# A change to a kernel

A Trainium2 kernel in Tile for eight cores. Each change is traced through the code before it is run; then its result is given, and at the end why.

## The inputs

From the reference program:

~~~python
kernel_name = 'mk_adaln_ffn_d1_seqx_r4_00b0e8'
~~~

The reference program's inputs, by name, type and shape, before any split over the cores:

~~~text
x: bfloat16 [32, 64, 1024]
cond_128: bfloat16 [32, 128]
fside_S_0: bfloat16 [64]
L0_cond_weight: bfloat16 [64, 16, 9]
L0_cond_c_weight: bfloat16 [64, 128]
L0_ffn_W: bfloat16 [1024, 1024]
L0_ffn_b: bfloat16 [1024]
L0_ffn_A: bfloat16 [4, 8, 1024]
L0_ffn_Bm: bfloat16 [4, 1024, 8]
L0_ffn_Wr: bfloat16 [4, 1024]
~~~

## The kernel

This version passes the check below.

~~~python
import numpy as np
import ml_dtypes
import concourse.bass as bass
from concourse import mybir
from concourse.libnrt import (
    PhysicalAddress,
    get_dma_mask_from_physical,
    logical_to_physical_core_id,
)
BF = mybir.dt.bfloat16
F32 = mybir.dt.float32
ACTF = mybir.ActivationFunctionType
ALU = mybir.AluOpType
AX = mybir.AxisListType
POOL = mybir.EngineType.Pool
SP = mybir.EngineType.SP
L = 1024
LB = 1032
GROUPS = [list(range(8))]
NARM = 256
CW = 256
def input_shard_spec():
    pair = ("core_a", "core_b")
    every = ("core_a", "core_b", "hbm")
    return {
        "x": (pair, None, None),
        "cond_128": (every, None),
        "L0_ffn_W": ("hbm", None),
        "L0_ffn_b": ("hbm",),
        "L0_ffn_Bm": (None, "hbm", None),
    }
def route(arm, rank):
    dst = logical_to_physical_core_id(
        arm.logical - arm.logical % 8 + rank, arm.node_id_4, trn_type="TRN2")
    pa = PhysicalAddress.from_phys(dst)
    return dict(pid=pa.pnc, routing_id=pa.rid,
                dma_engine_mask=get_dma_mask_from_physical(arm.pa.phys, dst))
def kernel(tc, ins, outs):
    with tc.manual_schedule():
        build(tc, ins, outs)
def build(tc, ins, outs):
    nc = tc.nc
    x, cond, side = ins["x"], ins["cond_128"], ins["fside_S_0"]
    cw, ccw = ins["L0_cond_weight"], ins["L0_cond_c_weight"]
    W, b, A, Bm, Wr = (ins["L0_ffn_" + k] for k in ("W", "b", "A", "Bm", "Wr"))
    out = outs[0]
    consts = np.zeros((128, 160), dtype=np.float32)
    consts[:, :128] = np.eye(128)
    for p in range(128):
        g = p // 16 % 2
        consts[p, 128 + 16 * g:144 + 16 * g] = 1.0
    ctab = nc.inline_tensor(consts.astype(ml_dtypes.bfloat16), name="ctab")
    with tc.tile_pool(name="sb", bufs=1) as sb, \
            tc.tile_pool(name="ps", bufs=1, space=bass.MemoryType.PSUM) as ps:
        cst = sb.tile([128, 160], BF, name="cst")
        wn = sb.tile([64, 144], BF, name="wn")
        xs = [sb.tile([128, 2, LB], BF, name=f"xs{t}") for t in range(2)]
        xr = [sb.tile([128, 2, 512], BF, name=f"xr{s}") for s in range(2)]
        sm = sb.tile([128, 128], BF, name="sm")
        srow = sb.tile([128, 64], BF, name="srow")
        ones = sb.tile([128, 128], BF, name="ones")
        ga_n = sb.tile([36, L], BF, name="ga_n")
        b_n = sb.tile([128, 4, 4, 8], BF, name="b_n")
        b_p = sb.tile([128, 4, 4, 8], BF, name="b_p")
        bt = sb.tile([128, 512], BF, name="bt")
        wnat = [sb.tile([128, L], BF, name=f"wnat{i}") for i in range(4)]
        WT = sb.tile([128, 8, 36 + 512], BF, name="WT")
        wz = sb.tile([128, 256], BF, name="wz")
        wdup = sb.tile([64, 11, 2, 16], BF, name="wdup")
        mk32 = sb.tile([128, 2], F32, name="mk32")
        prp = [sb.tile([128, 128], BF, name=f"prp{i}") for i in range(4)]
        yT = [sb.tile([128, 8, 2, 2, 32], BF, name=f"yT{t}") for t in range(2)]
        yS = [sb.tile([128, 8, 128], BF, name=f"yS{t}") for t in range(2)]
        recv = [sb.tile([128, 8, CW], BF, name=f"rv{k}") for k in range(8)]
        nc.scalar.dma_start(out=wn[:], in_=cw.rearrange("o c k -> o (c k)"))
        nc.scalar.preload_act_table(ACTF.Exp)
        nc.gpsimd.dma_start(out=cst[:], in_=ctab[:, :])
        for t in range(2):
            flat = xs[t][:].rearrange("p n l -> p (n l)")
            for lo, hi in ((0, 4), (1027, LB + 4), (LB + 1027, 2 * LB)):
                nc.vector.memset(flat[:, lo:hi], 0.0)
        nc.vector.memset(wz[:], 0.0)
        nc.vector.memset(sm[:], 0.0)
        nc.vector.memset(srow[:], 0.0)
        nc.gpsimd.dma_start(out=sm[0:64, :], in_=ccw[:, :])
        nc.gpsimd.dma_start(out=sm[64:68, :], in_=cond[:, :])
        nc.vector.memset(ones[:], 1.0)
        nc.vector.memset(wdup[:, 0], 0.0)
        nc.vector.memset(wdup[:, 10], 0.0)
        nc.vector.memset(bt[:], 0.0)
        for i in range(4):
            nc.vector.memset(prp[i][:, 32:128], 0.0)
            nc.vector.memset(prp[i][:, 32:33], 1.0)
        def load_w(eng, i):
            eng.dma_start(out=wnat[i][:], in_=W[i * 128:(i + 1) * 128, :])
        def load_r(eng, h, s):
            g = h ^ s
            eng.dma_start(
                out=xr[s][:],
                in_=x[4 * g:4 * g + 4, :, h * 512:(h + 1) * 512]
                .rearrange("(t n) c l -> (n c) t l", t=2))
        def load_x(h, t, n, gp):
            src = x[4 * h + 2 * t + n, gp * 32:gp * 32 + 32, :]
            nc.sync.dma_start(
                out=xs[t][gp * 64:gp * 64 + 64, n, 4:1027],
                in_=bass.AP(tensor=src.tensor, offset=src.offset,
                            ap=[[1, 2], [L, 32], [1, L - 1]]))
        for arm in tc.SwitchCoreId([SP], n=NARM):
            h = arm.logical % 2
            for n in range(2):
                for gp in range(2):
                    load_x(h, 0, n, gp)
            nc.sync.dma_start(out=ga_n[32:36, :], in_=Wr[:, :])
            load_w(nc.sync, 0)
            load_w(nc.sync, 1)
            load_w(nc.sync, 2)
            load_w(nc.sync, 3)
        nc.gpsimd.dma_start(out=srow[0:1, :], in_=side.rearrange("(a c) -> a c", a=1))
        nc.gpsimd.dma_start(out=ga_n[0:32, :], in_=A.rearrange("e r i -> (e r) i"))
        nc.gpsimd.dma_start(out=b_n[:], in_=Bm.rearrange("e (p j) r -> p e j r", j=4))
        with tc.collective(
            replica_groups=GROUPS, sems=12,
            shared_outs=[t_[:] for t_ in (*yS, *recv)],
        ) as cc:
            nc.gpsimd.dma_start(out=bt[32:33, :], in_=b.rearrange("(a c) -> a c", a=1))
            ident = cst[:, 0:128]
            misc = ps.tile([128, 512], F32, name="misc")
            def warm(n):
                for i in range(n):
                    nc.tensor.matmul(misc[:, 256:512], wz[:, 0:128], wz[:], start=True, stop=True)
            warm(10)
            wv = wn[:].rearrange("o (c k) -> o k c", k=9)
            nc.vector.tensor_copy(wdup[:, 1:10, 0, :], wv)
            nc.scalar.copy(wdup[:, 1:10, 1, :], wv)
            nc.vector.tensor_copy(mk32[:], cst[:, 128:160:16])
            pw = [ps.tile([128, 5, 32], F32, name=f"pw{i}", tag="bank", bufs=7) for i in range(2)]
            for d in range(10):
                for gp in range(2):
                    nc.tensor.matmul(
                        pw[d % 2][gp * 64:gp * 64 + 64, d // 2, :],
                        wdup[:, d:d + 2].rearrange("o s g c -> o (s g c)"),
                        cst[0:64, gp * 32:gp * 32 + 32], start=True, stop=True)
            t2 = sb.tile([128, 6, 4, 32], BF, name="t2")
            def toeplitz(r):
                m0 = r // 2
                src = pw[1 - r % 2]
                dst = t2[:, m0:m0 + 5, r, :]
                if r % 2 == 0:
                    nc.vector.tensor_tensor(
                        out=dst, in0=src[:],
                        in1=cst[:, 128:160].unsqueeze(1).to_broadcast([128, 5, 32]), op=ALU.mult)
                else:
                    for g in range(2):
                        nc.scalar.activation(
                            dst[:, :, 16 * g:16 * g + 16], src[:, :, 16 * g:16 * g + 16],
                            ACTF.Copy, scale=mk32[:, g:g + 1])
            smT = sb.tile([128, 68], BF, name="smT")
            beta = sb.tile([128, 4, 2, 32], F32, name="beta")
            def context():
                pm = ps.tile([128, 128], BF, name="pm", tag="bank", bufs=7)
                nc.tensor.transpose(pm[:], sm[:], ident)
                nc.vector.tensor_copy(smT[:], pm[:, 0:68])
            def bias():
                pb = ps.tile([128, 4, 64], F32, name="pb", tag="bank", bufs=7)
                nc.tensor.matmul(
                    pb[:], ones[:], srow[:].unsqueeze(1).to_broadcast([128, 4, 64]),
                    start=True, stop=False, skip_group_check=True)
                for n in range(4):
                    nc.tensor.matmul(
                        pb[:, n, :], smT[:, 64 + n:65 + n].to_broadcast([128, 128]), smT[:, 0:64],
                        start=False, stop=True, skip_group_check=True)
                nc.vector.tensor_copy(beta[:].rearrange("p n g c -> p n (g c)"), pb[:])
            prT = [sb.tile([128, 128], BF, name=f"prT{i}") for i in range(4)]
            def conv_half(t, hh):
                pc = [ps.tile([128, 4, 2, 32], F32, name=f"pc{gp}", tag="bank", bufs=7)
                      for gp in range(2)]
                for n in range(2):
                    for m in (1, 2, 3, 4, 0, 5):
                        for gp in range(2):
                            r0, r1 = (0, 2) if m == 0 else (2, 4) if m == 5 else (0, 4)
                            o = 512 * hh + 2 * m
                            nc.tensor.matmul(
                                pc[gp][:, r0:r1, n, :],
                                xs[t][gp * 64:gp * 64 + 64, n, o:o + 509:4],
                                t2[gp * 64:gp * 64 + 64, m, r0:r1, :],
                                start=(m == 1), stop=(m == 5), skip_group_check=True)
                return pc
            def conv_evac(t, hh, pc):
                for gp in range(2):
                    nc.vector.tensor_tensor(
                        out=yT[t][:, 4 * hh:4 * hh + 4, :, gp, :], in0=pc[gp][:],
                        in1=beta[:, 2 * t:2 * t + 2, gp, :].unsqueeze(1)
                        .to_broadcast([128, 4, 2, 32]),
                        op=ALU.add)
            def pos(kt):
                o = 512 * (kt // 4) + kt % 4
                return slice(o, o + 509, 4)
            def wtrans(ot):
                halves = []
                for i in range(2):
                    pt = ps.tile([128, 4, 128], BF, name="ptw", tag="bank", bufs=7)
                    for kt in range(4):
                        nc.tensor.transpose(pt[:, kt, :], wnat[ot][:, pos(4 * i + kt)], ident)
                    halves.append(pt)
                return halves
            def wmove(ot, engine):
                pt = ps.tile([128, 8, 128], BF, name="ptw", tag="bank", bufs=7)
                for kt in range(8):
                    nc.tensor.transpose(pt[:, kt, :], wnat[ot][:, pos(kt)], ident)
                dst = WT[:, :, 36 + 128 * ot:164 + 128 * ot]
                if engine is nc.scalar:
                    nc.scalar.copy(dst, pt[:])
                else:
                    nc.vector.tensor_copy(dst, pt[:])
            def wcopy(ot, i, pt, engine):
                dst = WT[:, 4 * i:4 * i + 4, 36 + 128 * ot:164 + 128 * ot]
                if engine is nc.scalar:
                    nc.scalar.copy(dst, pt[:])
                else:
                    nc.vector.tensor_copy(dst, pt[:])
            def router_weights():
                pg = ps.tile([128, 8, 36], BF, name="pga", tag="bank", bufs=7)
                for kt in range(8):
                    nc.tensor.transpose(pg[:, kt, :], ga_n[:, pos(kt)], cst[0:36, 0:36])
                nc.scalar.copy(WT[:, :, 0:36], pg[:])
            def lora_transpose():
                nc.scalar.copy(b_p[:], b_n[:].rearrange("p e j r -> p j e r"))
                pbt = ps.tile([128, 128], BF, name="pbt", tag="bank", bufs=7)
                nc.tensor.transpose(pbt[:], b_p[:].rearrange("p j e r -> p (j e r)"), ident)
                return pbt
            def lora_copy(pbt):
                btv = bt[0:32, :].rearrange("k (p j) -> k j p", j=4)
                for j in range(4):
                    nc.scalar.activation(btv[:, j], pbt[32 * j:32 * j + 32, :], ACTF.Copy, scale=2.0)
            def ycol(tl, kt):
                t = tl // 2
                return yS[t][:, kt, :] if tl % 2 else yT[t][:, kt].rearrange("p n g c -> p (n g c)")
            def logits(tl):
                pg = misc[:, 36 * tl:36 * tl + 36]
                for kt in range(8):
                    nc.tensor.matmul(
                        pg, ycol(tl, kt), WT[:, kt, 0:36], start=(kt == 0), stop=(kt == 7))
                return pg
            def gates(tl, pg):
                nmx = sb.tile([128, 1], F32, name=f"nmx{tl}")
                nc.vector.tensor_reduce(
                    out=nmx[:], in_=pg[:, 32:36], axis=AX.X, op=ALU.max, negate=True)
                ex = sb.tile([128, 4], F32, name=f"ex{tl}")
                sme = sb.tile([128, 1], F32, name=f"sme{tl}")
                nc.scalar.activation(ex[:], pg[:, 32:36], ACTF.Exp, bias=nmx[:], accum_out=sme[:])
                return ex, sme
            def gates_end(tl, pg, ex, sme):
                rs = sb.tile([128, 1], F32, name=f"rs{tl}")
                nc.vector.reciprocal(rs[:], sme[:])
                nc.vector.scalar_tensor_tensor(
                    out=prp[tl][:, 0:32].rearrange("p (e r) -> p e r", e=4),
                    in0=pg[:, 0:32].rearrange("p (e r) -> p e r", e=4), scalar=rs[:],
                    in1=ex[:].unsqueeze(2).to_broadcast([128, 4, 8]), op0=ALU.mult, op1=ALU.mult)
            def ptrans(tl, copy=nc.vector.tensor_copy):
                ppt = ps.tile([128, 128], BF, name="ppt", tag="bank", bufs=7)
                nc.tensor.transpose(ppt[:], prp[tl][:], ident)
                copy(prT[tl][:], ppt[:])
            acc = {}
            def base(k, between={}, with_logits=False):
                tl, c = k % 4, k // 4
                g = 36 if with_logits else 0
                po = ps.tile([128, g + CW], F32, name="po", tag="bank", bufs=7)
                for kt in range(8):
                    if kt in between:
                        between[kt]()
                    nc.tensor.matmul(
                        po[:], ycol(tl, kt), WT[:, kt, 36 + c * CW - g:36 + (c + 1) * CW],
                        start=(kt == 0), stop=False, skip_group_check=True)
                acc[k] = po[:, g:g + CW]
                return po[:, 0:36]
            def fin(k):
                tl, c = k % 4, k // 4
                po = acc.pop(k)
                sl = slice(c * CW, (c + 1) * CW)
                nc.tensor.matmul(po, prT[tl][:], bt[:, sl], start=False, stop=True,
                                 skip_group_check=True)
                nc.vector.tensor_tensor(
                    out=recv[k][:, 0, :], in0=po, in1=xr[tl % 2][:, tl // 2, sl], op=ALU.add)
            ov = out.rearrange("(p g t n) c l -> (n c) p g t l", g=2, t=2, n=2)
            def store(k, p0, p1):
                tl, c = k % 4, k // 4
                for h in range(2):
                    o = h * 512 + c * CW
                    nc.sync.dma_start(
                        out=ov[:, p0:p1, h ^ (tl % 2), tl // 2, o:o + CW],
                        in_=recv[k][:, 2 * p0 + h:2 * p1:2, :])
            late = {0: 10, 7: 11}
            def gather(arm, k):
                rank = arm.logical % 8
                if rank:
                    cc.remote_dma(
                        recv[k][:, rank, :], recv[k][:, 0, :],
                        remote_sem=cc.sems[late[k] if k in late and rank >= 4 else 2 + k],
                        **route(arm, 0))
                elif k in late:
                    cc.wait_inc(cc.sems[2 + k], 48, acquire=[recv[k][:, 1:4, :]])
                    store(k, 0, 2)
                    cc.wait_inc(cc.sems[late[k]], 32, acquire=[recv[k][:, 4:8, :]])
                    store(k, 2, 4)
                else:
                    cc.wait_inc(cc.sems[2 + k], 80, acquire=[recv[k][:, 1:8, :]])
                    store(k, 0, 4)
            def swap(arm, t):
                cc.remote_dma(
                    yS[t][:], yT[t][:].rearrange("p k n g c -> p k (n g c)"),
                    remote_sem=cc.sems[t], **route(arm, arm.logical % 8 ^ 1))
            def exchange_0(ks):
                for arm in tc.SwitchCoreId([POOL, SP], n=NARM):
                    rank = arm.logical % 8
                    if rank == 0:
                        cc.wait_entry_barrier(synchronizes=[])
                    swap(arm, 0)
                    for k in ks:
                        gather(arm, k)
                cc.wait_inc(cc.sems[0], 16, acquire=[yS[0][:]])
            def exchange_1(ks):
                for arm in tc.SwitchCoreId([POOL, SP], n=NARM):
                    gather(arm, ks[0])
                    swap(arm, 1)
                    for k in ks[1:]:
                        gather(arm, k)
                cc.wait_inc(cc.sems[1], 16, acquire=[yS[1][:]])
            def exchange_2(ks):
                for arm in tc.SwitchCoreId([POOL, SP], n=NARM):
                    for k in ks:
                        gather(arm, k)
            def chain(tl, pg):
                gates_end(tl, pg, *gates(tl, pg))
            warm(1)
            toeplitz(0)
            toeplitz(1)
            toeplitz(3)
            context()
            toeplitz(2)
            warm(2)
            bias()
            conv_evac(0, 0, conv_half(0, 0))
            router_weights()
            conv_evac(0, 1, conv_half(0, 1))
            nc.vector.memset(xr[0][:, :, 0:1], 0.0)
            for arm in tc.SwitchCoreId([SP], n=NARM):
                h = arm.logical % 2
                load_r(nc.sync, h, 0)
                for n in range(2):
                    for gp in range(2):
                        load_x(h, 1, n, gp)
                load_r(nc.sync, h, 1)
            w0 = wtrans(0)
            pbt = lora_transpose()
            wcopy(0, 0, w0[0], nc.scalar)
            wcopy(0, 1, w0[1], nc.vector)
            w1 = wtrans(1)
            wcopy(1, 0, w1[0], nc.scalar)
            pg = logits(0)
            wcopy(1, 1, w1[1], nc.vector)
            g = gates(0, pg)
            wmove(2, nc.scalar)
            lora_copy(pbt)
            gates_end(0, pg, *g)
            wmove(3, nc.vector)
            base(0, {7: lambda: ptrans(0)})
            base(4, {2: lambda: fin(0)})
            fin(4)
            exchange_0([0, 4])
            pg = base(1, with_logits=True)
            gates_end(1, pg, *gates(1, pg))
            conv_evac(1, 0, conv_half(1, 0))
            pc = conv_half(1, 1)
            conv_evac(1, 1, pc)
            ptrans(1, nc.scalar.copy)
            base(5, {4: lambda: fin(1)})
            pg = logits(2)
            g = gates(2, pg)
            fin(5)
            gates_end(2, pg, *g)
            exchange_1([1, 5])
            base(2)
            base(6, {0: lambda: ptrans(2), 3: lambda: fin(2)})
            pg = logits(3)
            g = gates(3, pg)
            fin(6)
            gates_end(3, pg, *g)
            base(3)
            base(7, {0: lambda: ptrans(3), 3: lambda: fin(3)})
            fin(7)
            exchange_2([2, 6, 3, 7])
~~~

## The check

Each version is built for the chip and then run in the instruction-level simulator with its race detector on. The run must end, and the outputs must be finite and agree with the reference within bounds. A version can fail by a data race, a semaphore race, a deadlock, NaN or inf, wrong values, a read of memory that it has not written, or a refusal by the build. The simulator fills memory that was never written with NaN and refuses most reads of bytes that still belong to an earlier tile. Tile gives a tile its slot at its first write; tiles of one tag take their slots in the order in which the code first writes them, while other ready work may be reordered; a deadlock over slots is found when the kernel is built. The race detector takes semaphore waits and drains, with what follows from them, as order. Queue order serves between TensorE's matmuls and transposes, except in the row-tile case below; on another engine it does not order a compute instruction's write after an earlier compute instruction's read, whatever the distance. It also counts as data races, when nothing orders them, two engines on one PSUM bank and 32-partition quadrant, reads included; two matmuls from different row tiles of one tiling mode into one bank and quadrant; and two Pool instructions in which different Q7 cores both read or both write the same 16 partitions, the cores being counted from each operand's start partition. A wait on an engine's compute instruction covers its earlier compute instructions. Most reads of SBUF or PSUM bytes last written under another tensor's name are refused, padding included.

## Change 1, to the kernel above

~~~diff
--- before.py
+++ after.py
@@ -14,6 +14,7 @@
 AX = mybir.AxisListType
 POOL = mybir.EngineType.Pool
 SP = mybir.EngineType.SP
+ACT = mybir.EngineType.Activation
 L = 1024
 LB = 1032
 GROUPS = [list(range(8))]
@@ -44,15 +45,11 @@
     cw, ccw = ins["L0_cond_weight"], ins["L0_cond_c_weight"]
     W, b, A, Bm, Wr = (ins["L0_ffn_" + k] for k in ("W", "b", "A", "Bm", "Wr"))
     out = outs[0]
-    consts = np.zeros((128, 160), dtype=np.float32)
-    consts[:, :128] = np.eye(128)
-    for p in range(128):
-        g = p // 16 % 2
-        consts[p, 128 + 16 * g:144 + 16 * g] = 1.0
+    consts = np.eye(128, dtype=np.float32)
     ctab = nc.inline_tensor(consts.astype(ml_dtypes.bfloat16), name="ctab")
     with tc.tile_pool(name="sb", bufs=1) as sb, \
             tc.tile_pool(name="ps", bufs=1, space=bass.MemoryType.PSUM) as ps:
-        cst = sb.tile([128, 160], BF, name="cst")
+        cst = sb.tile([128, 128], BF, name="cst")
         wn = sb.tile([64, 144], BF, name="wn")
         xs = [sb.tile([128, 2, LB], BF, name=f"xs{t}") for t in range(2)]
         xr = [sb.tile([128, 2, 512], BF, name=f"xr{s}") for s in range(2)]
@@ -66,8 +63,7 @@
         wnat = [sb.tile([128, L], BF, name=f"wnat{i}") for i in range(4)]
         WT = sb.tile([128, 8, 36 + 512], BF, name="WT")
         wz = sb.tile([128, 256], BF, name="wz")
-        wdup = sb.tile([64, 11, 2, 16], BF, name="wdup")
-        mk32 = sb.tile([128, 2], F32, name="mk32")
+        wd = sb.tile([64, 11, 16], BF, name="wd")
         prp = [sb.tile([128, 128], BF, name=f"prp{i}") for i in range(4)]
         yT = [sb.tile([128, 8, 2, 2, 32], BF, name=f"yT{t}") for t in range(2)]
         yS = [sb.tile([128, 8, 128], BF, name=f"yS{t}") for t in range(2)]
@@ -85,8 +81,7 @@
         nc.gpsimd.dma_start(out=sm[0:64, :], in_=ccw[:, :])
         nc.gpsimd.dma_start(out=sm[64:68, :], in_=cond[:, :])
         nc.vector.memset(ones[:], 1.0)
-        nc.vector.memset(wdup[:, 0], 0.0)
-        nc.vector.memset(wdup[:, 10], 0.0)
+        nc.vector.memset(wd[:, 0:11:10], 0.0)
         nc.vector.memset(bt[:], 0.0)
         for i in range(4):
             nc.vector.memset(prp[i][:, 32:128], 0.0)
@@ -99,17 +94,18 @@
                 out=xr[s][:],
                 in_=x[4 * g:4 * g + 4, :, h * 512:(h + 1) * 512]
                 .rearrange("(t n) c l -> (n c) t l", t=2))
-        def load_x(h, t, n, gp):
-            src = x[4 * h + 2 * t + n, gp * 32:gp * 32 + 32, :]
-            nc.sync.dma_start(
-                out=xs[t][gp * 64:gp * 64 + 64, n, 4:1027],
+        def load_x(eng, h, t, n, q):
+            src = x[4 * h + 2 * t + n, 16 * q:16 * q + 16, :]
+            eng.dma_start(
+                out=xs[t][32 * q:32 * q + 32, n, 4:1027],
                 in_=bass.AP(tensor=src.tensor, offset=src.offset,
-                            ap=[[1, 2], [L, 32], [1, L - 1]]))
-        for arm in tc.SwitchCoreId([SP], n=NARM):
+                            ap=[[1, 2], [L, 16], [1, L - 1]]))
+        for arm in tc.SwitchCoreId([SP, ACT], n=NARM):
             h = arm.logical % 2
             for n in range(2):
-                for gp in range(2):
-                    load_x(h, 0, n, gp)
+                for q in range(2):
+                    load_x(nc.sync, h, 0, n, q)
+                    load_x(nc.scalar, h, 0, n, 2 + q)
             nc.sync.dma_start(out=ga_n[32:36, :], in_=Wr[:, :])
             load_w(nc.sync, 0)
             load_w(nc.sync, 1)
@@ -129,33 +125,24 @@
                 for i in range(n):
                     nc.tensor.matmul(misc[:, 256:512], wz[:, 0:128], wz[:], start=True, stop=True)
             warm(10)
-            wv = wn[:].rearrange("o (c k) -> o k c", k=9)
-            nc.vector.tensor_copy(wdup[:, 1:10, 0, :], wv)
-            nc.scalar.copy(wdup[:, 1:10, 1, :], wv)
-            nc.vector.tensor_copy(mk32[:], cst[:, 128:160:16])
-            pw = [ps.tile([128, 5, 32], F32, name=f"pw{i}", tag="bank", bufs=7) for i in range(2)]
+            nc.vector.tensor_copy(wd[:, 1:10], wn[:].rearrange("o (c k) -> o k c", k=9))
+            pw = [ps.tile([128, 5, 16], F32, name=f"pw{i}", tag="bank", bufs=7) for i in range(2)]
             for d in range(10):
-                for gp in range(2):
-                    nc.tensor.matmul(
-                        pw[d % 2][gp * 64:gp * 64 + 64, d // 2, :],
-                        wdup[:, d:d + 2].rearrange("o s g c -> o (s g c)"),
-                        cst[0:64, gp * 32:gp * 32 + 32], start=True, stop=True)
-            t2 = sb.tile([128, 6, 4, 32], BF, name="t2")
+                for q in range(4):
+                    nc.tensor.matmul(
+                        pw[d % 2][32 * q:32 * q + 32, d // 2, :],
+                        wd[:, d:d + 2].rearrange("o s c -> o (s c)"),
+                        cst[0:64, 16 * q:16 * q + 16], start=True, stop=True)
+            t2 = sb.tile([128, 6, 4, 16], BF, name="t2")
             def toeplitz(r):
                 m0 = r // 2
-                src = pw[1 - r % 2]
                 dst = t2[:, m0:m0 + 5, r, :]
                 if r % 2 == 0:
-                    nc.vector.tensor_tensor(
-                        out=dst, in0=src[:],
-                        in1=cst[:, 128:160].unsqueeze(1).to_broadcast([128, 5, 32]), op=ALU.mult)
+                    nc.vector.tensor_copy(dst, pw[1][:])
                 else:
-                    for g in range(2):
-                        nc.scalar.activation(
-                            dst[:, :, 16 * g:16 * g + 16], src[:, :, 16 * g:16 * g + 16],
-                            ACTF.Copy, scale=mk32[:, g:g + 1])
+                    nc.scalar.copy(dst, pw[0][:])
             smT = sb.tile([128, 68], BF, name="smT")
-            beta = sb.tile([128, 4, 2, 32], F32, name="beta")
+            beta = sb.tile([128, 4, 64], BF, name="beta")
             def context():
                 pm = ps.tile([128, 128], BF, name="pm", tag="bank", bufs=7)
                 nc.tensor.transpose(pm[:], sm[:], ident)
@@ -169,29 +156,34 @@
                     nc.tensor.matmul(
                         pb[:, n, :], smT[:, 64 + n:65 + n].to_broadcast([128, 128]), smT[:, 0:64],
                         start=False, stop=True, skip_group_check=True)
-                nc.vector.tensor_copy(beta[:].rearrange("p n g c -> p n (g c)"), pb[:])
+                nc.vector.tensor_scalar_mul(beta[:], pb[:], 1.0 / 32)
             prT = [sb.tile([128, 128], BF, name=f"prT{i}") for i in range(4)]
             def conv_half(t, hh):
-                pc = [ps.tile([128, 4, 2, 32], F32, name=f"pc{gp}", tag="bank", bufs=7)
-                      for gp in range(2)]
+                pc = [ps.tile([128, 4, 2, 16], F32, name=f"pc{q}", tag="bank", bufs=7)
+                      for q in range(4)]
+                for q in range(4):
+                    row = slice(32 * q, 32 * q + 32)
+                    nc.tensor.matmul(
+                        pc[q][:], ones[row, :],
+                        beta[row, 2 * t:2 * t + 2, 16 * q:16 * q + 16].unsqueeze(1)
+                        .to_broadcast([32, 4, 2, 16]),
+                        start=True, stop=False, skip_group_check=True)
                 for n in range(2):
                     for m in (1, 2, 3, 4, 0, 5):
-                        for gp in range(2):
+                        for q in range(4):
+                            row = slice(32 * q, 32 * q + 32)
                             r0, r1 = (0, 2) if m == 0 else (2, 4) if m == 5 else (0, 4)
                             o = 512 * hh + 2 * m
                             nc.tensor.matmul(
-                                pc[gp][:, r0:r1, n, :],
-                                xs[t][gp * 64:gp * 64 + 64, n, o:o + 509:4],
-                                t2[gp * 64:gp * 64 + 64, m, r0:r1, :],
-                                start=(m == 1), stop=(m == 5), skip_group_check=True)
+                                pc[q][:, r0:r1, n, :], xs[t][row, n, o:o + 509:4],
+                                t2[row, m, r0:r1, :],
+                                start=False, stop=(m == 5), skip_group_check=True)
                 return pc
             def conv_evac(t, hh, pc):
-                for gp in range(2):
-                    nc.vector.tensor_tensor(
-                        out=yT[t][:, 4 * hh:4 * hh + 4, :, gp, :], in0=pc[gp][:],
-                        in1=beta[:, 2 * t:2 * t + 2, gp, :].unsqueeze(1)
-                        .to_broadcast([128, 4, 2, 32]),
-                        op=ALU.add)
+                for q in range(4):
+                    copy = nc.scalar.copy if q % 2 else nc.vector.tensor_copy
+                    g = 16 * (q % 2)
+                    copy(yT[t][:, 4 * hh:4 * hh + 4, :, q // 2, g:g + 16], pc[q][:])
             def pos(kt):
                 o = 512 * (kt // 4) + kt % 4
                 return slice(o, o + 509, 4)
@@ -257,22 +249,23 @@
                     in0=pg[:, 0:32].rearrange("p (e r) -> p e r", e=4), scalar=rs[:],
                     in1=ex[:].unsqueeze(2).to_broadcast([128, 4, 8]), op0=ALU.mult, op1=ALU.mult)
             def ptrans(tl, copy=nc.vector.tensor_copy):
-                ppt = ps.tile([128, 128], BF, name="ppt", tag="bank", bufs=7)
-                nc.tensor.transpose(ppt[:], prp[tl][:], ident)
-                copy(prT[tl][:], ppt[:])
+                ppt = misc[:, 192:256].bitcast(BF)
+                nc.tensor.transpose(ppt, prp[tl][:], ident)
+                copy(prT[tl][:], ppt)
             acc = {}
-            def base(k, between={}, with_logits=False):
+            def base(k, between={}, split=False):
                 tl, c = k % 4, k // 4
-                g = 36 if with_logits else 0
-                po = ps.tile([128, g + CW], F32, name="po", tag="bank", bufs=7)
-                for kt in range(8):
-                    if kt in between:
-                        between[kt]()
-                    nc.tensor.matmul(
-                        po[:], ycol(tl, kt), WT[:, kt, 36 + c * CW - g:36 + (c + 1) * CW],
-                        start=(kt == 0), stop=False, skip_group_check=True)
-                acc[k] = po[:, g:g + CW]
-                return po[:, 0:36]
+                po = ps.tile([128, CW], F32, name="po", tag="bank", bufs=7)
+                w = CW // 2 if split else CW
+                for i in range(8 * CW // w):
+                    if i in between:
+                        between[i]()
+                    j, kt = i // 8 * w, i % 8
+                    nc.tensor.matmul(
+                        po[:, j:j + w], ycol(tl, kt),
+                        WT[:, kt, 36 + c * CW + j:36 + c * CW + j + w],
+                        start=(i == 0), stop=False, skip_group_check=True)
+                acc[k] = po[:]
             def fin(k):
                 tl, c = k % 4, k // 4
                 po = acc.pop(k)
@@ -315,6 +308,8 @@
                     if rank == 0:
                         cc.wait_entry_barrier(synchronizes=[])
                     swap(arm, 0)
+                    for q in range(4):
+                        load_x(nc.gpsimd, rank % 2, 1, 1, q)
                     for k in ks:
                         gather(arm, k)
                 cc.wait_inc(cc.sems[0], 16, acquire=[yS[0][:]])
@@ -331,7 +326,7 @@
                         gather(arm, k)
             def chain(tl, pg):
                 gates_end(tl, pg, *gates(tl, pg))
-            warm(1)
+            warm(2)
             toeplitz(0)
             toeplitz(1)
             toeplitz(3)
@@ -346,9 +341,8 @@
             for arm in tc.SwitchCoreId([SP], n=NARM):
                 h = arm.logical % 2
                 load_r(nc.sync, h, 0)
-                for n in range(2):
-                    for gp in range(2):
-                        load_x(h, 1, n, gp)
+                for q in range(4):
+                    load_x(nc.sync, h, 1, 0, q)
                 load_r(nc.sync, h, 1)
             w0 = wtrans(0)
             pbt = lora_transpose()
@@ -362,18 +356,25 @@
             wmove(2, nc.scalar)
             lora_copy(pbt)
             gates_end(0, pg, *g)
-            wmove(3, nc.vector)
-            base(0, {7: lambda: ptrans(0)})
-            base(4, {2: lambda: fin(0)})
+            base(0)
+            ptrans(0)
+            w3 = wtrans(3)
+            wcopy(3, 0, w3[0], nc.vector)
+            wcopy(3, 1, w3[1], nc.scalar)
+            fin(0)
+            base(4, split=True)
+            pg = logits(1)
+            g = gates(1, pg)
             fin(4)
+            gates_end(1, pg, *g)
             exchange_0([0, 4])
-            pg = base(1, with_logits=True)
-            gates_end(1, pg, *gates(1, pg))
             conv_evac(1, 0, conv_half(1, 0))
+            base(1)
+            ptrans(1, nc.scalar.copy)
             pc = conv_half(1, 1)
+            fin(1)
             conv_evac(1, 1, pc)
-            ptrans(1, nc.scalar.copy)
-            base(5, {4: lambda: fin(1)})
+            base(5)
             pg = logits(2)
             g = gates(2, pg)
             fin(5)
~~~

### Trace

1. The diff, hunk by hunk.
 - `ACT` is added as an engine name.
 - `cst` shrinks to [128,128]; the mask columns go.
 - `wdup` [64,11,2,16] and `mk32` become `wd` [64,11,16]; its memset covers rows 0 and 10.
 - `load_x` takes an engine and a quarter `q` and fills 32 partitions of `xs`; the first switch runs on SP and ACT.
 - `pw` becomes [128,5,16], `t2` [128,6,4,16], and `beta` BF [128,4,64] scaled by 1/32.
 - `conv_half` uses four `pc` banks of tag "bank", K=32 row tiles, and bias by matmul; `conv_evac` becomes plain copies on two engines.
 - `ptrans` writes `misc[:, 192:256]` viewed as BF.
 - `base` drops `with_logits` and gains `split`.
 - `exchange_0` issues four gpsimd loads of `xs[1]`, n=1.
 - `warm(1)` becomes `warm(2)`; the SP arm loads only n=0 of `xs[1]`.
 - The tail changes: `wtrans(3)` replaces `wmove(3)`, and `logits(1)`, `gates(1)` and `gates_end(1)` come before `exchange_0`.

2. Do the new weights match x? `wd[:, d:d+2]` as "o (s c)" is [64,32], so `pw` partition 32q+16s+c and column j hold wd[16q+j, d+s, c]. `load_x` gives partition 32q+16s+c the channel 16q+c shifted by s. The layouts agree, and each quarter is one group of 16, so no mask is needed. Row 0 and row 10 come from `wd[:, 0:11:10]`, rows 1 to 9 from the copy of `wn`. All 11 rows are written before d=0 and d=9 read them.

3. Is every part of `t2` that is read written? r=0,1 fill m=0..4, r=2,3 fill m=1..5. The matmuls read r 0:2 at m=0, r 2:4 at m=5, and all r at m=1..4. Covered. VectorE reads `pw[1]` and ScalarE reads `pw[0]`, which are separate banks.

4. Bias: `pb` has the same row on every partition. `beta` holds bias/32, and `ones[row, :]` sums 32 rows, giving the bias rounded to bf16. The channels 16q:16q+16 go to `yT[..., q // 2, g:g + 16]` with g=16*(q%2), so channel order is kept.

5. Row tiles: q=0..3 start at partitions 0, 32, 64, 96, legal for K=32. Could two row tiles share a bank? Each `pc[q]` is its own tile padded to a bank. A later tile in that slot waits for the evacuating copy, which waited on the earlier matmuls. The bias matmul with `start=True` covers all 128 columns of the tile, so all later `start=False` matmuls accumulate on set bits.

6. Slots: "bank" has 7 and `misc` is the eighth bank. The greatest load is `base(1)`'s `po` plus four `pc` of `conv_half(1, 1)`, five live. `fin(1)` follows on the same queue. While `po` of k=0 is live, `wtrans(3)` takes two. No cycle of slots forms.

7. `ptrans` in `misc`: 64 fp32 columns at 192 hold 128 bf16, clear of the logits (at most column 144) and the warm region (256 on). The transpose clears the bank's bits, as the Trainium skill's PSUM text describes, but no logits group is open: `logits(0)` ended before `ptrans(0)`, and `logits(1)` starts after it. Both are in one tensor, so same-bank accesses of two engines are serialised.

8. `base(4, split=True)`: w=128, 16 trips. i=0 has j=0, kt=0, start; i=7 is the last of the first half; i=8 has j=128, kt=0 without start. The bits there were cleared by i=0, so it overwrites; i=15 ends. `fin(4)` adds over all 256 columns. Right values.

9. Loads of `xs[1]`: n=0 on SP, n=1 on POOL in `exchange_0`, traced before `conv_half(1, 0)`. They write positions 4 to 1026 only, outside the memset ranges. On POOL they follow `swap(arm, 0)`, which needs only the entry barrier and `yT[0]`, neither dependent on them. No hang there.

10. `wtrans(3)` after `base(0)`: `base(0)` reads WT columns 36 to 291, filled by ot 0 and 1. `base(4)` reads 292 to 547, after both `wcopy(3, …)`.

11. What fills `yS[0]` before `logits(1)`? `ycol(1, kt)` has t=0 and tl%2=1, so it is `yS[0][:, kt, :]`. The only writer is the partner core's `swap(arm, 0)`, a remote DMA with `remote_sem=cc.sems[0]`. The only line that ties its arrival to this core is `cc.wait_inc(cc.sems[0], 16, acquire=[yS[0][:]])` at the end of `exchange_0`.

12. The tail now reads `base(4, split=True)`, `pg = logits(1)`, `g = gates(1, pg)`, `fin(4)`, `gates_end(1, …)`, then `exchange_0([0, 4])`. The read stands before the acquire. In the kernel above, `base(1, with_logits=True)` came after it. Dependencies run from earlier accesses to later ones, so `logits(1)` at kt=0, kt=4 and kt=7 gets no wait on semaphore 0.

13. Could some other wait order it? TensorE has waited on `yT[0]`, weights and local copies, none of which follows from the partner's increment of `sems[0]`. The entry barrier precedes the swap and says nothing of its landing. So the partner's write and this core's read of `yS[0]` are unordered on all cores.

14. Which sign shows first? The swap is asked for on POOL once `yT[0]` is ready. Between that and `logits(1)`, TensorE does about 32 weight transposes, `logits(0)`, `base(0)` and `base(4)`, several µs; the Trainium skill's DMA text puts a fixed cost near 2 µs on a transfer. The data has then probably landed, with finite values but no order. If a local dependency held the swap behind the read, unwritten bytes would be read instead.

15. Remaining: `base(1)` and `base(5)` come after `exchange_0` and are covered by its wait. `logits(2)` uses `yT[1]`, and `logits(3)` follows `exchange_1`. Only `logits(1)` is exposed.

16. Weighing: the convolution rewrite holds. The moved `logits(1)` reads a remote-written buffer ahead of its only acquire, on every schedule. A data race on `yS[0]` is the forecast; a read of unwritten memory is the nearest alternative.

Verdict before the run: it fails with a data race (chance of passing: 4 in 100).

### Result

The version read memory that it had not written, or went out of bounds.

~~~text
concourse.bass_interp.WorkerFailure: Worker process crashed during simulation: 1 (exit code 1), 2 (exit code 1), 3 (exit code 1), 4 (exit code 1), 5 (exit code 1), 6 (exit code 1), 7 (exit code 1), 8 (exit code 1)
Worker 1 raised RuntimeError: Attempt to read data for sbuf tensor yS0_128 (id: 32) accessed memory that's uninitialized
(The other workers' errors are in this exception's `raised`, and on stderr.)
~~~

## Trying a fix

Steps 11 to 13 found it, and step 14 named this sign: `yS0_128`, reported by worker 1, is `yS[0]`, read uninitialized by `logits(1)` before the acquire in `exchange_0`. The repair must put that acquire first, with `fin(4)` still ahead because `gather` sends `recv[4]`.

~~~diff
--- before.py
+++ after.py
@@ -364,9 +364,9 @@
             fin(0)
             base(4, split=True)
+            fin(4)
+            exchange_0([0, 4])
             pg = logits(1)
             g = gates(1, pg)
-            fin(4)
             gates_end(1, pg, *g)
-            exchange_0([0, 4])
             conv_evac(1, 0, conv_half(1, 0))
             base(1)
~~~

Every read of `yS[0]` now follows the acquire and waits for 16 on `cc.sems[0]`. The swap needs only `yT[0]` and the entry barrier, so no cycle forms. `logits(1)` ends before `ptrans(1)` writes `misc`, and PSUM demand stays within seven slots. The first stop may have hidden a fault in the new POOL loads or in the row-tiled `conv_half` for `xs[1]`, but their counts and ranges recount correctly. Chance of passing: 88 in 100.

The patched version passed the check.

The run confirms that acquiring `yS[0]` before `logits(1)` cures the fault on the simulator; the patched version was not run on a chip. The hunk also tests `fin(4)` ahead of the gates, but not alone. The logits and gates could also stand after `conv_evac(1, 0, conv_half(1, 0))`, before `base(1)`, untried here.

## Why change 1 failed

`cc.wait_inc` as called here only declares that the semaphore will gain a count. It holds no engine, and this core's later reads and writes of the acquired buffer wait for the count, not its earlier ones. Before the change, `base(1, with_logits=True)` stood after `exchange_0` and had that wait. A chip would be harmed too (not run): the code leaves the matmul no wait for the partner's data, so it can consume whatever the buffer holds.

The trace in hindsight. Steps 11 to 13 found the place and the missing wait; step 14 leaned the wrong way on how it would show. It held that the swap is asked for "once `yT[0]` is ready", then let about 32 transposes and `base(0)` and `base(4)` outlast a DMA of about 2 µs. The assumption was that nothing local holds the swap behind the read.

In the printed code `exchange_0([0, 4])` stands after `pg = logits(1)`, and `swap` lists `yS[t][:]` as destination. Why the data had not landed, the message does not show. Step 14 named this case, and step 16 ranked it second to the race. In the patched order `logits(1)` stands after the swap, so this read cannot hold it.

The patched version passed without any change to the convolution, the loads or `ptrans`.

To carry over. When a consumer of a remotely written buffer is moved, check that it still follows, in written order, the `wait_inc` that acquires the buffer. If it does not and nothing else has written those bytes, weigh an uninitialized read ahead of a race judged from estimated DMA times.
